# A change to a kernel

A Trainium2 kernel in raw Bass. Each change is traced through the code before it is run; then its result is given, and at the end why.

## The kernel

This version passes the check below. Parts that the changes do not touch are left out, as marked.

~~~python
from contextlib import ExitStack
import concourse.bass as bass
from concourse import mybir
F32 = mybir.dt.float32
F32R = mybir.dt.float32r
ALU = mybir.AluOpType
ACT = mybir.ActivationFunctionType
X = mybir.AxisListType.X
ds = bass.ds
P = 128
B, T, D = 2, 512, 1024
S = 1024
DC = D // P
TT = T // P
H0, KV0, HD0 = 32, 8, 32
R0 = H0 // KV0
H1, KV1, HD1 = 32, 4, 128
R1 = H1 // KV1
S1 = S + T
# ... lines 20 to 26 left out
SCALE0 = 1.0 / float(HD0) ** 0.5
# ... lines 28 to 41 left out
UT = C0 // 2
GT = R0 * UT
NT0 = KV0 * GT
NK0 = 3 * HD0
# ... lines 46 to 48 left out
NACC = 96
X_WO0, X_B0, X_WO1, X_BW = 0, 8, 9, 41
NA = 45
NDONE = 7 * 11
NEV = 40
SLOT_S, SLOT_C, SLOT_E, SLOT_V, SLOT_A, SLOT_F, NSLOT = 0, 2, 4, 6, 8, 12, 16
STAGE = ([SLOT_C, SLOT_C + 1, SLOT_E, SLOT_E + 1]
         + [SLOT_S, SLOT_S + 1, SLOT_E, SLOT_E + 1, SLOT_V, SLOT_V + 1, SLOT_C, SLOT_C + 1] * 2
         + [SLOT_A + i for i in range(4)] + [SLOT_F + i for i in range(4)])
NST = len(STAGE)
ST_K0, ST_K1, ST_V1, ST_KV1 = 0, 4, 12, 20
PT1 = 3
NPT = 3
# ... lines 62 to 68 stand in the diff
NDV = 33
def block_program(nc, x_in, ctxT, w_kv0, w_kv1, wq0, wo0, lnw, wbase, bbase, a0, b0, wr0,
                  wq1, wo1, aw, bw, wr1, keysT, out):
    ctx = ExitStack()
    with ctx:
        def sb(name, shape, dt, stack=ctx):
            return stack.enter_context(nc.sbuf_tensor(name, shape, dt))
        def sem(name):
# ... lines 77 to 83 stand in the diff
        act = sb("act", [P, DC, T], F32)
        xn = act[:, :, :].rearrange("p (t a) n -> p t (a n)", t=TT)
# ... lines 86 to 91 stand in the diff
        ah = sb("ah", [P, 2, T], F32R)
        al = sb("al", [P, 2, T], F32R)
        sgh, sgl = ah, al
        ident = sb("ident", [P, P], F32)
        lnw_sb = sb("lnw_sb", [P, DC], F32)
        wr0_raw = sb("wr0_raw", [P, DC, E0], F32)
        wr1_raw = sb("wr1_raw", [P, DC, RD1], F32)
        wrp = [sb(f"wrp{i}", [P, DC, RM], F32R) for i in range(2)]
        keys_sb = sb("keys_sb", [RM, E1], F32)
        neghalf = sb("neghalf", [P, TT], F32)
        stats = sb("stats", [P, TT, 12], F32)
        mv = sb("mv", [P, TT, 2], F32)
        halfsum = sb("halfsum", [P, TT, 2], F32)
        nmean = sb("nmean", [P, TT], F32)
        sqsum = sb("sqsum", [P, TT], F32)
        ve = sb("ve", [P, TT], F32)
        rstd = sb("rstd", [P, TT], F32)
        nmax = sb("nmax", [P, 2, TT], F32)
        rs = sb("rs", [P, 2, TT, R0], F32)
        rinv = sb("rinv", [P, 2, TT], F32)
        pv = sb("pv", [P, TT, 14], F32)
        m8 = sb("m8", [P, TT, 8], F32)
        rp = sb("rp", [P, TT, 8], F32)
        mr = sb("mr", [P, TT, 14], F32)
        ex0 = sb("ex0", [P, TT, E0], F32)
        comb = sb("comb", [P, TT, E0], F32)
# ... lines 118 to 123 stand in the diff
        with ExitStack() as part:
            ex = sb("ex", [P, RX0, 2 * T], F32, part)
        xh = sb("xh", [P, DC, T], F32R)
        xl = sb("xl", [P, DC, T], F32R)
        with ExitStack() as part:
            v0h = sb("v0h", [P, C0, KV0 * HD0], F32R, part)
            v0l = sb("v0l", [P, C0, KV0 * HD0], F32R, part)
            with ExitStack() as inner:
                ch = sb("ch", [P, DC, S], F32R, inner)
                cl = sb("cl", [P, DC, S], F32R, inner)
                craw = sb("craw", [P, 2, S], F32, inner)
                stx = sb("stx", [P, 4, T], F32R, inner)
            with ExitStack() as inner:
                kp = sb("kp", [P, 3, S], F32R, inner)
                qp = sb("qp", [P, 3, R0, T], F32R, inner)
                qh = sb("qh", [P, KV0, T], F32R, inner)
                ql = sb("ql", [P, KV0, T], F32R, inner)
                vx = sb("vx", [P, 2, C0, HD0], F32, inner)
                esum = sb("esum", [P, R0, 2 * T], F32, inner)
        with ExitStack() as part:
            e1 = sb("e1", [P, 2 * TT, S1], F32, part)
            qwh2 = sb("qwh2", [P, DC, P], F32R, part)
            qwl2 = sb("qwl2", [P, DC, P], F32R, part)
            ph1 = sb("ph1", [P, PT1, T], F32R, part)
            pl1 = sb("pl1", [P, PT1, T], F32R, part)
            k1h = sb("k1h", [P, S1], F32R, part)
            k1l = sb("k1l", [P, S1], F32R, part)
            v1h = sb("v1h", [P, C1, P], F32R, part)
            v1l = sb("v1l", [P, C1, P], F32R, part)
            q1h = sb("q1h", [P, 2, T], F32R, part)
            q1l = sb("q1l", [P, 2, T], F32R, part)
            rb1 = sb("rb1", [P, T], F32, part)
        with ExitStack() as part:
            bias_sb = sb("bias_sb", [P, D], F32, part)
            gwide0 = sb("gwide0", [P, TT, P], F32, part)
            logT = sb("logT", [RM, T], F32, part)
        with ExitStack() as part:
            sc1 = sb("sc1", [P, TT, E1], F32, part)
            sc2 = sb("sc2", [P, TT, E1], F32, part)
            sc3 = sb("sc3", [P, TT, E1], F32, part)
            ex1 = sb("ex1", [P, TT, E1], F32, part)
            m16 = sb("m16", [P, TT, 16], F32, part)
            q16T = sb("q16T", [RM, T], F32, part)
            gwide1 = sb("gwide1", [P, TT, N1], F32, part)
        ps = ctx.enter_context(nc.psum_tensor("ps", [P, 8, 512], F32))
# ... lines 169 to 173 left out
        OB0, RB0 = 6, 7
        st_bank = lambda c: 3 + c % 3
# ... lines 176 to 209 left out
        q_packed = [[sem(f"q_packed{i}{j}") for j in range(R0)] for i in range(2)]
# ... lines 211 to 213 left out
        m_stored = sem("m_stored")
        m_packed = [sem(f"m_packed{i}") for i in range(2)]
        vx_ready = sem("vx_ready")
        ones0_laid = sem("ones0_laid")
        ones_laid = sem("ones_laid")
        s0_ready = sem("s0_ready")
        mx0_done = sem("mx0_done")
        nm_hi = sem("nm_hi")
        nm_found = sem("nm_found")
        nm_less = sem("nm_less")
        nm_lo = sem("nm_lo")
        st_ready = sem("st_ready")
# ... lines 226 to 232 stand in the diff
        s_ready = sem("s_ready")
        mx_done = sem("mx_done")
        e_done = sem("e_done")
        rinv_done = sem("rinv_done")
        inv1_stored = sem("inv1_stored")
        rb1_landed = sem("rb1_landed")
        t_ready = sem("t_ready")
        p_hi = sem("p_hi")
        p_lo = sem("p_lo")
        p_used = sem("p_used")
        act_done = sem("act_done")
        ff_pe = sem("ff_pe")
# ... lines 245 to 250 left out
        dve_steps = sem("dve_steps")
# ... lines 252 to 254 left out
        block = ctx.enter_context(nc.Block())
        def G(b, w):
            return b * NG + (w + 1 + 2)
        def tile1(b, h, j, t):
            return b * NTILE + h * (R1 * TT) + (j * TT + t)
        def chunk1(b, h, j, c):
            return b * NCHUNK + h * (R1 * C1) + (j * C1 + c)
        def unit1(b, h, j):
            return b * NU + h * R1 + j
        def tile0(b, g, j, u):
            return b * NT0 + (g * GT + u * R0 + j)
        def chunk0(b, g, j, u, i):
# ... lines 267 to 272 stand in the diff
            return g == KV0 - 1 or (g == KV0 - 2 and u >= 2)
        def item0(b, g, k):
            return b * (KV0 * NI0) + (g * NI0 + k)
        def item_bank(g, k):
            n = g * NI0 + k
            return SB0 + n % 2 if n < NE0 else SB0 + (n - NE0) % 3
        def ahead0(g, i):
            places = [2 * i + 12, 2 * i + 13]
            return [(g + 1 + k // NI0, k % NI0) for k in places if g + 1 + k // NI0 < KV0]
        def early0(n):
            if n < 2 * GT:
                return [(0, n)]
            if n == 2 * GT + 3:
                return [(1, 0)]
            return [(1, n - 2 * GT - 4)] if n > 2 * GT + 4 else []
# ... lines 288 to 305 left out
        def stage(i):
# ... lines 307 to 311 left out
            if slot < SLOT_E:
                k = slot - SLOT_C
                return craw[:, k, 0:T].bitcast(F32R), craw[:, k, T:2 * T].bitcast(F32R)
# ... lines 315 to 321 left out
            if slot >= SLOT_F:
                k = slot - SLOT_F
                return e1[:, TT + k, 0:T].bitcast(F32R), e1[:, TT + k, T:2 * T].bitcast(F32R)
# ... lines 325 to 327 left out
        def _(sp):
            def wait(semaphore, value):
                sp.wait_ge(semaphore, value)
                sp.sem_inc(sp_steps, 1)
            sp.sem_inc(out_stored, 16)
            for b in range(B):
                def load_g(w, src, cols=D, extra=0, of=b):
                    wait(g_lo, of * NG + extra + (w + 1))
                    sp.dma_start(graw[:, w % 2, 0:cols], src).then_inc(g_landed[w % 2], 16)
                def load_q(u, src):
                    wait(q_lo, u + 1)
                    sp.dma_start(qraw[:, :, :], src).then_inc(q_landed, 16)
                def rows(w, c, lo=0, n=D):
                    return w[c * P:(c + 1) * P, lo:lo + n]
                def wq0_tile(g):
                    return wq0.rearrange("(c p) n -> p c n", p=P)[:, :, ds(g * P, P)]
                def wq1_tile(n):
                    return wq1.rearrange("(c p) n -> p c n", p=P)[:, :, ds(n * P, P)]
                def load_ctx(pas, c, of=b):
                    if c >= 2:
                        wait(ctx_lo, of * (2 * DC) + (pas * DC + c - 1))
                    sp.dma_start(craw[:, c % 2, :], ctxT[ds(of, 1), c * P:(c + 1) * P, :].rearrange("a p s -> p (a s)")).then_inc(ctx_landed[c % 2], 16)
                def load_x(t):
                    sp.dma_start(x[:, t, :], x_in[ds(b, 1), t * P:(t + 1) * P].rearrange("a p d -> p (a d)")).then_inc(x_landed[t], 16)
                if b > 0:
                    wait(out_stored, b * (TT * 16) + 16)
                    load_x(0)
                    load_x(1)
                for c in range(DC):
# ... lines 357 to 359 left out
                    if b == 0 and c == 1:
                        sp.dma_start(lnw_sb[:, :], lnw).then_inc(const_dma, 16)
                        sp.dma_start(wr0_raw[:, :, :], wr0.rearrange("(c p) e -> p c e", p=P)).then_inc(const_dma, 16)
                        sp.dma_start(wr1_raw[:, :, :], wr1.rearrange("(c p) e -> p c e", p=P)).then_inc(const_dma, 16)
                        wait(dve_c, 4)
                        for row in (0, RL):
                            sp.dma_start(keys_sb[row:row + RD1, :], keysT).then_inc(const_dma, 16)
                    if 2 <= c < 6 and (b == 0 or c >= 4):
                        load_x(c - 2)
                def store(i, acc, dst_h, dst_l):
                    wait(acc_evac, b * NACC + (acc + 2))
                    high, low = stage(i)
                    sp.dma_start(dst_h, high.bitcast(F32)).then_inc(st_done[STAGE[i]], 16)
                    sp.dma_start(dst_l, low.bitcast(F32)).then_inc(st_done[STAGE[i]], 16)
                def wait_stores(first, last):
                    for slot in sorted(set(STAGE[first:last])):
                        wait(*stored(b, max(i for i in range(first, last) if STAGE[i] == slot)))
                def k0_dst(part, i):
                    return k0s[ds(b, 1), part, (i // 2) * P:(i // 2 + 1) * P, (i % 2) * T:(i % 2 + 1) * T].rearrange("a p s -> p (a s)")
                def k1_dst(part, h, s0):
                    return k1s[ds(b, 1), part, h, :, s0:s0 + T].rearrange("a p s -> p (a s)")
                def v1_dst(part, c):
                    return v1s[ds(b, 1), part, c].rearrange("a p n -> p (a n)")
# ... lines 383 to 387 left out
                load_g(G_Q0 + 3, wq0_tile(3))
                def pack_k(g):
                    for r in range(3):
                        sp.dma_start(kp[r * HD0:(r + 1) * HD0, g % 3, :].bitcast(F32),
                                     k0s[ds(b, 1), r // 2, g * HD0:(g + 1) * HD0, :].rearrange("a p s -> p (a s)")).then_inc(k_packed[g % 2], 16)
                def pack_q(g, j):
                    for r in range(3):
                        sp.dma_start(qp[r * HD0:(r + 1) * HD0, g % 3, j, :].bitcast(F32),
                                     (qh, ql)[r % 2][j * HD0:(j + 1) * HD0, g, :].bitcast(F32)).then_inc(q_packed[g % 2][j], 16)
                def pack_max(g):
                    wait(nm_lo, b * KV0 + g + 1)
                    sp.dma_start(max0s[ds(b, 1), g].rearrange("a k (n t) -> n (a k) t", t=TT), nmp[:, :, :].bitcast(F32)).then_inc(m_stored, 16)
# ... lines 400 to 405 stand in the diff
                pack_k(1)
                wait(acc_evac, b * NACC + (A_Q0 + 2))
                for j in range(R0):
                    pack_q(0, j)
                load_g(G_Q0 + 4, wq0_tile(4))
                wait(acc_evac, b * NACC + (A_Q0 + 3))
                for j in range(R0):
                    pack_q(1, j)
                for g in range(5, KV0):
                    load_g(G_Q0 + g, wq0_tile(g))
                load_g(G_WO0, rows(wo0, 0))
                pack_max(0)
                load_g(G_WO0 + 1, rows(wo0, 1))
                wait(acc_evac, b * NACC + (A_Q0 + 9))
                for g in range(KV0):
                    if g + 2 < KV0:
                        if g > 0:
                            wait(st_ready, chunk0(b, g, 0, 0, 0))
# ... lines 424 to 437 stand in the diff
                    load_ctx(1, c - 2)
                load_ctx(1, 6)
                load_g(G_K1, rows(w_kv1, 0, 0, 512), 512)
                load_ctx(1, 7)
                for c in range(1, DC):
                    load_g(G_K1 + c, rows(w_kv1, c, 0, 512), 512)
                load_g(G_A0, a0.rearrange("(c p) n -> p c n", p=P))
                load_g(G_BASE, rows(wbase, 0))
                for i in range(8):
                    store(ST_K1 + i, A_K1 + i, k1_dst(0, i // 2, (i % 2) * T), k1_dst(1, i // 2, (i % 2) * T))
                    if i == 3:
                        load_g(G_BASE + 1, rows(wbase, 1))
# ... lines 450 to 454 left out
                def load_k1(h, lo, hi):
                    for part, dst in ((0, k1h), (1, k1l)):
                        sp.dma_start(dst[:, lo:hi].bitcast(F32), k1s[ds(b, 1), part, ds(h, 1), :, lo:hi].rearrange("a h p s -> p (a h s)")).then_inc(k1_landed, 16)
                def load_v1(h, lo, hi):
                    for part, dst in ((0, v1h), (1, v1l)):
                        sp.dma_start(dst[:, lo:hi, :].bitcast(F32), v1s[ds(b, 1), part, lo:hi, :, ds(h * HD1, HD1)].rearrange("a c p n -> p (a c) n")).then_inc(v1_landed, 16)
# ... lines 461 to 484 left out
                def load_wo1(h, c):
                    load_g(G_WO1 + c, wo1[ds(h * (R1 * HD1) + c * P, P), :], extra=h * DC)
                def store_inv1(u, j):
                    wait(rinv_done, u + 1)
                    sp.dma_start(inv1s[ds(u, 1), :].rearrange("a (p t) -> p (a t)", p=P), rinv[:, j % 2, :]).then_inc(inv1_stored, 16)
                def load_inv1(u):
                    wait(act_done, u + 1)
                    wait(inv1_stored, u * 16 + 16)
                    sp.dma_start(rb1[:, :], inv1s[ds(u, 1), :].to_broadcast([P, T])).then_inc(rb1_landed, 16)
                for h in range(KV1):
                    load_wo1(h, 0)
                    load_wo1(h, 1)
                    for j in range(R1):
# ... lines 498 to 503 left out
                        if j == R1 - 2 and h + 1 < KV1:
                            wait(s_ready, tile1(b, h + 1, 0, 0))
# ... lines 506 to 509 left out
                    if h + 1 < KV1:
                        wait(p_used, chunk1(b, h + 1, 0, 0) + NUSED)
# ... lines 512 to 519 left out
                if b + 1 < B:
                    wait(p_used, chunk1(b, KV1 - 1, R1 - 1, C1 - 1) + (1 + NUSED))
# ... lines 522 to 524 left out
                def store_out(t):
                    wait(acc_evac, b * NACC + (A_BW + 2 * t + 3))
                    sp.dma_start(out[ds(b, 1), t * P:(t + 1) * P].rearrange("a p d -> p (a d)"), x[:, t, :]).then_inc(out_stored, 16)
                store_out(0)
                for t in range(1, 3):
                    if b + 1 < B:
# ... lines 531 to 534 left out
            sp.wait_ge(out_stored, B * (TT * 16) + 16)
        @block.tensor
        def _(pe):
# ... lines 538 to 541 left out
            pe.sem_inc(g_used, 2)
            pe.sem_inc(p_used, NUSED)
            pe.sem_inc(qt_done, 1)
            for b in range(B):
                def wait_acc(n):
                    pe.wait_ge(acc_evac, b * NACC + (n + 1))
                def gemm(w0, extra, acc, chunks, before=None):
                    n = len(chunks)
                    for c in range(n):
                        s = (w0 + c) % 2
                        for wait in chunks[c][0]:
                            wait()
# ... lines 554 to 564 left out
                def evacuated(n, extra=0):
                    def wait(k):
                        pe.wait_ge(acc_evac, b * NACC + extra + (n + k + 2))
                    return wait
                def kv0_bank(c, s, k):
                    if k < 4:
                        w = slice((k // 2) * P, (k // 2 + 1) * P)
                        m = slice((k % 2) * T, (k % 2 + 1) * T)
# ... lines 573 to 589 left out
                def split_x(p):
                    def wait(c):
                        pe.wait_ge(xt_lo, b * (4 * DC) + (p * DC + c + 1))
                    return wait
# ... lines 594 to 637 left out
                def scores0(g, j, u):
                    if j == 0 and u == 0:
                        pe.wait_ge(m_packed[g % 2], b * (KV0 // 2 * 16) + (g // 2 + 1) * 16)
                    for i in range(2):
                        c, n = 2 * u + i, chunk0(b, g, j, u, i)
                        pe.wait_ge(exp0_done, n + 1)
                        pe.matmul(ps[:, st_bank(n - 2 * b * NT0), :], kp[0:NK0 + 2, g % 3, c * P:(c + 1) * P],
                                  qp[0:NK0 + 2, g % 3, j, :], start=True, stop=True).then_inc(st_ready, 1)
                def strip(j):
                    return slice(j * HD0, (j + 1) * HD0)
                def pv0(g, u, i):
                    first, last = u == 0 and i == 0, u == UT - 1 and i == 1
                    if first:
                        pe.wait_ge(vx_ready, b * KV0 + g + 1)
                        pe.wait_ge(ones0_laid, 1)
# ... lines 653 to 666 stand in the diff
                    pe.wait_ge(pair_added, R0 * (pair0(b, g, p) + 1))
# ... lines 668 to 674 stand in the diff
                                           start=p == 0 and i == 0, stop=p == 1 and i == 1, skip_group_check=True)
                    mm.then_inc(pair_used, 1)
                wait_acc(A_Q0 + 8)
                for g in range(KV0):
                    for i in range(GT):
                        u, j = divmod(i, R0)
                        scores0(g, j, u)
                        if g + 1 < KV0:
                            stream0(ahead0(g, i))
                        if g == KV0 - 2 and i == 15:
                            pair_sums(g, 0)
                        if j == R0 - 1 and (g > 0 or u > 0):
                            for half in range(2):
                                pv0(*((g, u - 1) if u > 0 else (g - 1, UT - 1)), half)
# ... lines 689 to 691 left out
                            pair_sums(g - 1, 1)
                for i in range(2):
                    pv0(KV0 - 1, UT - 1, i)
                def out_bank(sh, sl):
                    def bank(c, s, k):
                        w = slice((k // 2) * P, (k // 2 + 1) * P)
                        m = slice((k % 2) * 512, (k % 2 + 1) * 512)
                        return [(ps[:, k, :], sh(c)[:, w], sl(c)[:, w], gh[:, s, m], gl[:, s, m], True, True)]
                    return bank
                def split_act(i, extra=0):
                    return [lambda: pe.wait_ge(a_lo, b * NA + extra + (i + 1))]
                ring_bank = out_bank(lambda c: ah[:, c % 2, :], lambda c: al[:, c % 2, :])
                def output0_read(k):
# ... lines 705 to 711 stand in the diff
                    m = slice((k % 2) * T, (k % 2 + 1) * T)
                    return [(ps[:, k, :], gh[:, s, w], gl[:, s, w], ch[:, c, m], cl[:, c, m], True, True)]
                gemm(G_K1, 0, A_K1, [(ctx_chunk(1, c), k1_bank) for c in range(DC)], evacuated(A_WO0))
                transpose_x(1, evacuated(A_K1))
                def router(p):
                    for c in range(DC):
                        split_x(p)(c)
                        w = wrp[p // 2][:, c, :]
                        pe.matmul(ps[0:RM, ROUTER, :], w, xh[:, c, :], start=c == 0, stop=False)
                        mm = pe.matmul(ps[0:RM, ROUTER, :], w, xl[:, c, :], start=False, stop=c == DC - 1)
                    mm.then_inc(ff_pe, 1)
                router(1)
# ... lines 724 to 860 left out
        def _(sc):
            def hi(o, i, scale=1.0):
                return sc.activation(o, i, ACT.Copy, scale=scale)
            sc.sem_inc(e_done, 2)
            sc.sem_inc(exp0_done, 3)
            for b in range(B):
# ... lines 867 to 897 left out
                g_split(G_Q0)
                for k in range(8):
                    evac(k, stage(ST_K0 + k)[0] if k < 4 else v0h[:, 2 * k - 8:2 * k - 6, :].rearrange("p a n -> p (a n)"), F_KV0, G_KV0 + 7)
                g_split(G_Q0 + 1)
                xt_split(0)
                for i in range(ST_K0, ST_K1):
                    sc.wait_ge(*stored(b, i))
                for g in range(KV0):
                    sc.wait_ge(g_used, G(b, G_Q0 + g))
                    hi(qh[:, g, :], ps[:, g, :], SCALE0).then_inc(ev_hi, 1)
                    g_split(G_Q0 + g + 2)
                def q_evac(h, j, o, scale):
# ... lines 910 to 925 stand in the diff
                def p_split(n, bank, o, slot, slots):
# ... lines 927 to 941 stand in the diff
                    a_split(c, G_WO0 + c)
                    ctx_split(1, c - 2)
                ctx_split(1, 6)
                g_split(G_K1)
                ctx_split(1, 7)
                for c in range(1, DC):
                    g_split(G_K1 + c)
                g_split(G_A0)
                for k in range(8):
                    wait_slot(sc, b, ST_K1 + k)
                    evac(k, stage(ST_K1 + k)[0], F_K1, G_K1 + 7)
                g_split(G_BASE)
                xt_split(1)
                sc.wait_ge(ff_dve, b * NFD + 2)
                sc.activation(ex0[:, :, :], comb[:, :, :], ACT.Exp).then_inc(ff_act, 1)
                sc.wait_ge(g_used, G(b, G_A0))
                sc.copy(act[:, 1, :], ps[:, LOW0, :]).then_inc(ff_act, 1)
# ... lines 959 to 979 left out
                for h in range(KV1):
                    def exp1(j, t):
                        sc.wait_ge(mx_done, tile1(b, h, j, t) + 1)
                        k = s_bank(j, t)
                        sc.activation(e1[:, (j % 2) * TT + t, :], ps[:, k:k + 3, :].rearrange("p a n -> p (a n)"),
                                      ACT.Exp, bias=nmax[:, j % 2, t:t + 1], accum_out=rs[:, j % 2, t, 0:1]).then_inc(e_done, 1)
# ... lines 986 to 1024 left out
                for c in range(2, DC):
                    g_split(G_Z + c)
                    if c == 4:
                        sc.wait_ge(ff_dve, b * NFD + 6)
                        sc.activation(ex1[:, :, :], sc3[:, :, :], ACT.Exp).then_inc(ff_act, 1)
                    if c == 6:
                        sc.wait_ge(ff_pe, b * NFP + 6)
                        for k in range(ZB):
                            cp = sc.copy(act[:, ZB + k, :], ps[:, GATE1[k], :])
# ... lines 1034 to 1041 left out
        def _(po):
            po.sem_inc(g_lo, 2)
            po.sem_inc(q_lo, 1)
            po.memset(neghalf[:, :], -0.5).then_inc(pool_c, 1)
            po.memset(ones0[:, :], 1.0).then_inc(ones0_laid, 1)
            po.memset(ident[:, :], 0.0).then_inc(pool_c, 1)
            po.wait_ge(pool_c, 2)
            po.affine_select(out=ident[:, :], in_=ident[:, :], compare_op=ALU.not_equal, fill=1.0, base=0,
                             pattern=[[-1, P]], channel_multiplier=1).then_inc(const_ready, 1)
            for b in range(B):
                def lo(o, i, h):
                    return po.tensor_tensor(o, i, h.bitcast(F32), ALU.subtract)
                def g_split(w, extra=0):
                    po.wait_ge(g_hi, b * NG + extra + (w + 1))
# ... lines 1056 to 1058 left out
                def q_split(u):
                    po.wait_ge(q_hi, u + 1)
                    lo(qws[u % 2][1][:, :, :], qraw[:, :, :], qws[u % 2][0][:, :, :]).then_inc(q_lo, 1)
                def inv_root(i):
                    po.wait_ge(ln_dve, b * NLN + (i + 1))
                    po.tensor_tensor(rstd[:, :], ve[:, :], neghalf[:, :], ALU.pow).then_inc(ln_pool, 1)
                def ctx_split(pas, c):
                    if b == 0 and pas == 0 and c == 0:
                        return
                    if b == 0 and pas == 0 and c == 1:
                        po.wait_ge(ctx_lo, 1)
                        po.sem_inc(pool_steps, 1)
                    po.wait_ge(ctx_hi, b * (2 * DC) + (pas * DC + c + 1))
# ... lines 1072 to 1077 left out
                def lay_values(g):
                    if g > 1:
                        po.wait_ge(pv0_done, round0(b, g - 1, 0, 0))
                        po.sem_inc(pool_steps, 1)
                    own = slice(g * HD0, (g + 1) * HD0)
                    po.tensor_tensor(vx[:, g % 2, :, :], v0h[:, :, own].bitcast(F32), v0l[:, :, own].bitcast(F32), ALU.add).then_inc(vx_ready, 1)
                for w in range(G_Q0, G_Q0 + 4):
                    g_split(w)
                po.wait_ge(ev_hi, b * NEV + (V_Q0 + 1))
                po.sem_inc(pool_steps, 1)
                po.wait_ge(g_lo, G(b, G_Q0 + 3))
                po.sem_inc(pool_steps, 1)
                po.memset(kp[NK0:NK0 + 2, :, :].bitcast(F32), 1.0).then_inc(ones_laid, 1)
                po.wait_ge(ones_laid, b + 1)
                po.sem_inc(pool_steps, 1)
                lay_values(0)
                lay_values(1)
                for w in range(G_Q0 + 4, G_WO0 + 2):
                    g_split(w)
                def add_pair(g, p):
                    if pair0(b, g, p) > 0:
                        po.wait_ge(pair_used, pair0(b, g, p))
# ... lines 1100 to 1109 stand in the diff
                for g in range(KV0):
                    if 0 < g < KV0 - 1:
# ... lines 1112 to 1121 stand in the diff
                        scale0(KV0 - 1)
                    ctx_split(1, c - 2)
                ctx_split(1, 6)
                g_split(G_K1)
                ctx_split(1, 7)
                for c in range(1, DC):
                    g_split(G_K1 + c)
                    if c == 3:
                        inv_root(2)
                po.wait_ge(xn_ready, b * (4 * TT) + 2 * TT)
                po.wait_ge(bias_landed, b * 16 + 16)
                for t in range(TT):
                    add = po.tensor_tensor(x[:, t, :], x[:, t, :], bias_sb[:, :], ALU.add)
                add.then_inc(bias_added, 1)
# ... lines 1136 to 1142 left out
                for h in range(KV1):
# ... lines 1144 to 1146 left out
                    for c in range(R1):
                        g_split(G_WO1 + c, h * DC)
                        po.wait_ge(a_hi, b * NA + h * R1 + (X_WO1 + c + 1))
# ... lines 1150 to 1156 left out
        def _(v):
            v.sem_inc(p_lo, NPT)
            v.sem_inc(acc_evac, 1)
            v.sem_inc(act_done, 1)
            v.sem_inc(qt_lo, 1)
            v.sem_inc(mx0_done, 3)
# ... lines 1163 to 1175 left out
            for b in range(B):
                links = [0]
                def link(ins):
# ... lines 1179 to 1181 left out
                    v.sem_inc(dve_steps, 1)
# ... lines 1183 to 1196 left out
                def norm(p):
                    row_stats(x, p == 0)
                    v.tensor_scalar(ve[:, :], mv[:, :, 1], EPS, None, ALU.add).then_inc(ln_dve, 1)
# ... lines 1200 to 1209 left out
                    link(v.tensor_tensor(ve[:, :], ve[:, :], mv[:, :, 1], ALU.add))
                    v.tensor_scalar(ve[:, :], ve[:, :], EPS, None, ALU.add).then_inc(ln_dve, 1)
# ... lines 1212 to 1225 left out
                def add_banks(phase, w_last, ph_extra=0, w_extra=0):
                    for k in range(8):
                        wait_bank(v, b, phase, k, w_last, ph_extra, w_extra)
                        xs = x[:, k // 2, (k % 2) * 512:(k % 2 + 1) * 512]
                        v.tensor_tensor(xs, ps[:, k, :], xs, ALU.add).then_inc(acc_evac, 1)
                def add_last():
                    def center(t):
                        added(A_WO1 + 8 * (KV1 - 1) + 2 * t + 2)
                        v.sem_inc(dve_steps, 1)
                        v.tensor_scalar(nmean[:, t:t + 1], halfsum[:, t, 0:1], halfsum[:, t, 1:2], -1.0 / D, ALU.add, ALU.mult).then_inc(ln_mean, 1)
                    for k in range(8):
# ... lines 1237 to 1239 left out
                        v.scalar_tensor_tensor(out=xs, in0=ps[:, k, :], scalar=1.0, in1=xs, op0=ALU.mult, op1=ALU.add,
# ... lines 1241 to 1244 left out
                def norm_last():
                    v.wait_ge(ln_sq, b * TT + TT)
                    v.sem_inc(dve_steps, 1)
                    v.tensor_scalar(ve[:, :], sqsum[:, :], 1.0 / D, EPS, ALU.mult, ALU.add).then_inc(ln_dve, 1)
                    v.wait_ge(ln_pool, b * NLN + NLN)
                    for t in range(TT):
                        v.tensor_scalar(xn[:, t, :], x[:, t, :], nmean[:, t:t + 1], rstd[:, t:t + 1], ALU.add, ALU.mult).then_inc(xn_ready, 1)
# ... lines 1252 to 1264 left out
                def max0(g, k):
                    j, t, half = k // (2 * TT), k // 2 % TT, k % 2
                    v.wait_ge(s0_ready, b * (2 * NT0) + (g * 2 * GT + k + 1))
                    v.tensor_reduce(half0[:, j, t, half:half + 1], ps[:, item_bank(g, k), :], X, ALU.max).then_inc(mx0_done, 1)
                def join_max0(g):
                    v.wait_ge(mx0_done, item0(b, g, 2 * GT) + 3)
                    v.sem_inc(dve_steps, 1)
                    halves = half0[:, :, :, :].rearrange("p j t a -> p (j t) a")
                    high = nmp[:, 0:R0, :].rearrange("p j t -> p (j t)")
# ... lines 1274 to 1276 left out
                    v.sem_inc(dve_steps, 1)
                    v.tensor_reduce(nm0[:, :, 1], high.bitcast(F32).unsqueeze(2), X, ALU.max, negate=True).then_inc(nm_less, 1)
                    v.wait_ge(nm_found, b * KV0 + g + 1)
                    v.sem_inc(dve_steps, 1)
                    v.wait_ge(nm_less, b * KV0 + g + 1)
                    v.sem_inc(dve_steps, 1)
                    v.tensor_reduce(nmp[:, R0:2 * R0, :].rearrange("p j t -> p (j t)").bitcast(F32), nm0[:, :, :], X, ALU.add).then_inc(nm_lo, 1)
                def stream0(items):
                    for g, k in items:
                        max0(g, k)
                        if k == 2 * GT - 1:
# ... lines 1288 to 1294 left out
                def q_evac(i, j, o, scale, h):
                    v.wait_ge(qt_hi, i + 1)
                    scaled_lo(o, ps[:, q_bank(j), :], scale, h).then_inc(qt_lo, 1)
                def p_split(n, bank, o, h, slot):
                    v.wait_ge(p_hi, n + 1)
                    lo(o[:, slot, :], ps[:, bank, :], h[:, slot, :]).then_inc(p_lo, 1)
                def invert(u, o, i, exps):
                    v.wait_ge(e_done, exps)
                    v.reciprocal(o, i).then_inc(rinv_done, 1)
                def scale_out(u, o, rb, n):
                    v.wait_ge(p_used, n + (1 + NUSED))
                    v.wait_ge(rb1_landed, u * 16 + 16)
# ... lines 1307 to 1325 stand in the diff
                invert0(KV0 - 1)
                for c in range(2, DC):
                    a_split(c, X_WO0 + c)
                add_banks(F_WO0, G_WO0 + 7)
                added(A_WO0 + 8)
                norm(1)
                for k in range(8):
                    evac(k, V_K1 + k, *reversed(stage(ST_K1 + k)))
                xt_split(1)
                v.wait_ge(ff_pe, b * NFP + 1)
                v.tensor_copy(logT[:, :], ps[0:RM, ROUTER, :]).then_inc(ff_dve, 1)
                v.wait_ge(ff_pe, b * NFP + 2)
                routed = ps[:, ROUTED, :].rearrange("p (t e) -> p t e", t=TT)
                link(v.tensor_copy(comb[:, :, :], routed[:, :, 0:E0]))
                link(v.tensor_tensor(comb[:, :, :], routed[:, :, RL:RL + E0], comb[:, :, :], ALU.add))
                link(v.tensor_reduce(t4[:, 0, :], comb[:, :, :], X, ALU.max))
                v.tensor_tensor(comb[:, :, :], comb[:, :, :], t4[:, 0, :].unsqueeze(2).to_broadcast([P, TT, E0]), ALU.subtract).then_inc(ff_dve, 1)
                v.wait_ge(ff_act, b * NFA + 1)
                link(v.tensor_reduce(t4[:, 1, :], ex0[:, :, :], X, ALU.add))
                link(v.reciprocal(t4[:, 2, :], t4[:, 1, :]))
                link(v.tensor_tensor(pv[:, :, 0:E0], ex0[:, :, :], t4[:, 2, :].unsqueeze(2).to_broadcast([P, TT, E0]), ALU.mult))
# ... lines 1347 to 1349 left out
                v.tensor_tensor(t4[:, 3, :], m8[:, :, 0], m8[:, :, 1], ALU.add)
# ... lines 1351 to 1354 left out
                v.reciprocal(t4[:, 0, :], t4[:, 3, :])
                link(v.tensor_tensor(ex0[:, :, :], mr[:, :, 0:E0], pv[:, :, 0:E0], ALU.not_equal))
                link(v.tensor_tensor(comb[:, :, :], ex0[:, :, :], pv[:, :, 0:E0], ALU.mult))
                link(v.scalar_tensor_tensor(out=comb[:, :, :], in0=comb[:, :, :], scalar=GAIN0, in1=t4[:, 0, :].unsqueeze(2).to_broadcast([P, TT, E0]),
                                            op0=ALU.mult, op1=ALU.mult))
                v.tensor_copy(gwide0[:, :, :].rearrange("p t (e r) -> p (t e) r", r=RK0),
                              comb[:, :, :].rearrange("p t e -> p (t e)").unsqueeze(2).to_broadcast([P, TT * E0, RK0])).then_inc(ff_dve, 1)
# ... lines 1362 to 1426 left out
                v.tensor_tensor(sc3[:, :, :], sc1[:, :, :], m16[:, :, 0:1].to_broadcast([P, TT, E1]), ALU.subtract).then_inc(ff_dve, 1)
                v.wait_ge(ff_act, b * NFA + 3)
                link(v.tensor_tensor(sc1[:, :, :], ex1[:, :, :], sc2[:, :, :], ALU.mult))
                link(v.tensor_reduce(t4[:, 0, :], sc1[:, :, :], X, ALU.add))
                link(v.reciprocal(t4[:, 1, :], t4[:, 0, :]))
                link(v.scalar_tensor_tensor(out=sc1[:, :, :], in0=sc1[:, :, :], scalar=GAIN1, in1=t4[:, 1, :].unsqueeze(2).to_broadcast([P, TT, E1]),
                                            op0=ALU.mult, op1=ALU.mult))
                v.tensor_copy(gwide1[:, :, :].rearrange("p t (e r) -> p (t e) r", r=RK1),
                              sc1[:, :, :].rearrange("p t e -> p (t e)").unsqueeze(2).to_broadcast([P, TT * E1, RK1])).then_inc(ff_dve, 1)
# ... lines 1436 to 1448 left out
def _layout(np, a):
    t = lambda w: np.ascontiguousarray(w.T)
    return {
        "x_in": a["x"],
        "ctxT": np.ascontiguousarray(a["ctx_4096"].transpose(0, 2, 1)),
        "w_kv0": np.concatenate([a["L0_xattn_wk"].T, a["L0_xattn_wv"].T], axis=1),
# ... lines 1455 to 1470 left out
def kernel(**inputs):
# ... lines 1472 to 1477 left out
    for name, a in _layout(_np, {k: _np.asarray(v) for k, v in inputs.items()}).items():
        a = _np.ascontiguousarray(a)
        arrays[f"in_{name}_dram"] = a
        args.append(nc.dram_tensor(f"in_{name}_dram", a.shape, _mybir.dt.from_np(a.dtype), kind="ExternalInput").ap())
    args.append(nc.dram_tensor("out_0_dram", (B, T, D), _mybir.dt.float32, kind="ExternalOutput").ap())
# ... lines 1483 to 1485 left out
~~~

## The check

Each version is built for the chip and then run in the instruction-level simulator with its race detector on. The run must end, and the outputs must be finite and agree with the reference within bounds. A version can fail by a data race, a semaphore race, a deadlock, NaN or inf, wrong values, a read of memory that it has not written, or a refusal by the build. The simulator fills memory that was never written with NaN and refuses most reads of bytes that still belong to an earlier tile. The race detector takes semaphore waits and drains, with what follows from them, as order. Queue order serves between TensorE's matmuls and transposes, except in the row-tile case below; on another engine it does not order a compute instruction's write after an earlier compute instruction's read, whatever the distance. It also counts as data races, when nothing orders them, two engines on one PSUM bank and 32-partition quadrant, reads included; two matmuls from different row tiles of one tiling mode into one bank and quadrant; and two Pool instructions in which different Q7 cores both read or both write the same 16 partitions, the cores being counted from each operand's start partition. A wait on an engine's compute instruction covers its earlier compute instructions. Most reads of SBUF or PSUM bytes last written under another tensor's name are refused, padding included.

## Change 1, to the kernel above

~~~diff
--- before.py
+++ after.py
@@ -62,7 +62,7 @@
 NUSED = 4
 KVL = 8 * 16
 LAG1 = 2
-RX0 = 8
+RX0, RE0 = 8, 11
 NI0 = 2 * GT
 NE0 = 44
 NPAIR = 2 * (KV0 - 2) + 1
@@ -77,7 +77,9 @@
             return ctx.enter_context(nc.semaphore(name))
         k0s = nc.dram_tensor("k0s", [B, 2, KV0 * HD0, S], F32).ap()
         k1s = nc.dram_tensor("k1s", [B, 2, KV1, P, S1], F32).ap()
+        sum0s = nc.dram_tensor("sum0s", [B, KV0, R0 * T], F32).ap()
         max0s = nc.dram_tensor("max0s", [B, KV0, 2 * R0, T], F32).ap()
+        inv0s = nc.dram_tensor("inv0s", [B, KV0, R0 * T], F32).ap()
         inv1s = nc.dram_tensor("inv1s", [B * H1, T], F32).ap()
         v1s = nc.dram_tensor("v1s", [B, 2, C1, P, KV1 * HD1], F32).ap()
         x = sb("x", [P, TT, D], F32)
@@ -86,6 +88,8 @@
         graw = sb("graw", [P, 2, D], F32)
         gh = sb("gh", [P, 2, D], F32R)
         gl = sb("gl", [P, 2, D], F32R)
+        with ExitStack() as part:
+            more0 = sb("more0", [P, RE0 - RX0, 2 * T], F32, part)
         qraw = sb("qraw", [P, DC, P], F32)
         qwh = sb("qwh", [P, DC, P], F32R)
         qwl = sb("qwl", [P, DC, P], F32R)
@@ -118,6 +122,9 @@
         half0 = sb("half0", [P, R0, TT, 2], F32)
         nm0 = sb("nm0", [P, R0 * TT, 2], F32)
         nmp = sb("nmp", [P, 2 * R0, TT], F32R)
+        row0 = sb("row0", [P, T], F32)
+        sum0 = sb("sum0", [P, R0 * T // P], F32)
+        inv0 = sb("inv0", [P, R0 * T // P], F32)
         rb0 = sb("rb0", [P, T], F32)
         ones0 = sb("ones0", [P, HD0], F32)
         t4 = sb("t4", [P, 4, TT], F32)
@@ -226,7 +233,12 @@
         exp0_done = sem("exp0_done")
         pv0_done = sem("pv0_done")
         o0_free = sem("o0_free")
+        row0_out = sem("row0_out")
+        sum0_stored = sem("sum0_stored")
+        sum0_landed = sem("sum0_landed")
         inv0_done = sem("inv0_done")
+        inv0_stored = sem("inv0_stored")
+        rb0_landed = sem("rb0_landed")
         pair_added = sem("pair_added")
         pair_used = sem("pair_used")
         act0_done = sem("act0_done")
@@ -267,6 +279,11 @@
             return 2 * tile0(b, g, j, u) + i
         def round0(b, g, u, i):
             return b * (KV0 * C0) + g * C0 + 2 * u + i
+        def room0(g, j, u):
+            n = (g * GT + u * R0 + j) % RE0
+            if n < RX0:
+                return ex[:, n, :]
+            return more0[:, n - RX0, :]
         def pair0(b, g, p):
             return b * NPAIR + 2 * g + p
         def direct0(g, u):
@@ -400,6 +417,23 @@
                     wait(m_stored, (b * KV0 + g + 1) * 16)
                     sp.dma_start(qp[NK0:NK0 + 2, g % 3, :, :].rearrange("r j n -> r (j n)").bitcast(F32),
                                  max0s[ds(b, 1), g].rearrange("a (r j) n -> (a r) (j n)", r=2)).then_inc(m_packed[g % 2], 16)
+                def store_sums(g):
+                    wait(row0_out, b * KV0 + g + 1)
+                    for j in range(R0):
+                        sp.dma_start(sum0s[ds(b, 1), g, j * T:(j + 1) * T], row0[j * HD0:j * HD0 + 1, :]).then_inc(sum0_stored, 16)
+                def load_sums(g):
+                    wait(sum0_stored, (b * KV0 + g + 1) * 64)
+                    sp.dma_start(sum0[:, :], sum0s[ds(b, 1), g, :].rearrange("a (p n) -> (a p) n", p=P)).then_inc(sum0_landed, 16)
+                def store_inverses(g):
+                    wait(inv0_done, b * KV0 + g + 1)
+                    sp.dma_start(inv0s[ds(b, 1), g, :].rearrange("a (p n) -> (a p) n", p=P), inv0[:, :]).then_inc(inv0_stored, 16)
+                def load_inverses(g):
+                    wait(inv0_stored, (b * KV0 + g + 1) * 16)
+                    if g > 0:
+                        wait(act0_done, b * KV0 + g)
+                    for j in range(R0):
+                        sp.dma_start(rb0[j * HD0:(j + 1) * HD0, :],
+                                     inv0s[ds(b, 1), g, j * T:(j + 1) * T].to_broadcast([HD0, T])).then_inc(rb0_landed, 16)
                 wait_stores(ST_K0, ST_K1)
                 wait(acc_evac, b * NACC + (A_KV0 + 9))
                 pack_k(0)
@@ -424,14 +458,24 @@
                         pack_k(g + 2)
                         for j in range(R0):
                             pack_q(g + 2, j)
+                    if g > 0:
+                        store_sums(g - 1)
+                        load_sums(g - 1)
+                        store_inverses(g - 1)
                     if g + 1 < KV0:
                         pack_max(g + 1)
-                    else:
+                    if g > 0:
+                        load_inverses(g - 1)
+                    if g + 1 == KV0:
                         load_g(G_WO0 + 2, rows(wo0, 2))
                         load_g(G_WO0 + 3, rows(wo0, 3))
                 wait(pv0_done, round0(b, KV0 - 1, UT - 1, 1) + 1)
                 load_ctx(1, 0)
                 load_ctx(1, 1)
+                store_sums(KV0 - 1)
+                load_sums(KV0 - 1)
+                store_inverses(KV0 - 1)
+                load_inverses(KV0 - 1)
                 sp.dma_start(bias_sb[:, :], bbase.rearrange("(a d) -> a d", a=1).to_broadcast([P, D])).then_inc(bias_landed, 16)
                 for c in range(4, DC):
                     load_g(G_WO0 + c, rows(wo0, c))
@@ -653,14 +697,14 @@
                         if b * KV0 + g > 0:
                             pe.wait_ge(o0_free, b * KV0 + g)
                     if first and direct0(g, u):
-                        pe.wait_ge(inv0_done, b * KV0 + g)
+                        pe.wait_ge(row0_out, b * KV0 + g)
                     pe.wait_ge(exp0_done, chunk0(b, g, R0 - 1, u, i) + 4)
                     for j in range(R0):
-                        e = ex[:, (tile0(b, g, j, u) - b * NT0) % RX0, i * T:(i + 1) * T]
+                        e = room0(g, j, u)[:, i * T:(i + 1) * T]
                         mm = pe.matmul(ps[strip(j), OB0, :], vx[:, g % 2, 2 * u + i, :], e, start=first, stop=last, skip_group_check=True)
                     if direct0(g, u):
                         for j in range(R0):
-                            e = ex[:, (tile0(b, g, j, u) - b * NT0) % RX0, i * T:(i + 1) * T]
+                            e = room0(g, j, u)[:, i * T:(i + 1) * T]
                             mm = pe.matmul(ps[strip(j), RB0, :], ones0[:, :], e, start=first, stop=last, skip_group_check=True)
                     mm.then_inc(pv0_done, 1)
                 def pair_sums(g, p):
@@ -668,7 +712,7 @@
                     if p == 0:
                         pe.wait_ge(ones0_laid, 1)
                         if b * KV0 + g > 0:
-                            pe.wait_ge(inv0_done, b * KV0 + g)
+                            pe.wait_ge(row0_out, b * KV0 + g)
                     for i in range(2):
                         for j in range(R0):
                             mm = pe.matmul(ps[strip(j), RB0, :], ones0[:, :], esum[:, j, i * T:(i + 1) * T],
@@ -705,7 +749,7 @@
                     if k == OB0:
                         pe.wait_ge(o0_free, b * KV0 + KV0)
                     if k == RB0:
-                        pe.wait_ge(inv0_done, b * KV0 + KV0)
+                        pe.wait_ge(row0_out, b * KV0 + KV0)
                 gemm(G_WO0, 0, A_WO0, [(split_act(X_WO0 + c), ring_bank) for c in range(DC)], output0_read)
                 def k1_bank(c, s, k):
                     w = slice((k // 2) * P, (k // 2 + 1) * P)
@@ -910,16 +954,16 @@
                     sc.wait_ge(qt_done, head1(b, h, j) + 2)
                     hi(o, ps[:, q_bank(j), :], scale).then_inc(qt_hi, 1)
                 def exp0(g, j, u):
-                    n = tile0(b, g, j, u) - b * NT0
-                    row = g * UT + u - 2
-                    if row >= 0:
+                    user = g * GT + u * R0 + j - RE0
+                    if user >= 0:
+                        row, head = divmod(user, R0)
                         sc.wait_ge(pv0_done, round0(b, *divmod(row, UT), 1) + 1)
-                    if row >= 0 and not direct0(*divmod(row, UT)):
-                        sc.wait_ge(pair_added, R0 * pair0(b, row // UT, row % UT // 2) + j + 1)
+                        if not direct0(*divmod(row, UT)):
+                            sc.wait_ge(pair_added, R0 * pair0(b, row // UT, row % UT // 2) + head + 1)
                     for i in range(2):
                         c = chunk0(b, g, j, u, i)
                         sc.wait_ge(st_ready, c + 1)
-                        sc.activation(ex[:, n % RX0, i * T:(i + 1) * T], ps[:, st_bank(c - 2 * b * NT0), :], ACT.Exp).then_inc(exp0_done, 1)
+                        sc.activation(room0(g, j, u)[:, i * T:(i + 1) * T], ps[:, st_bank(c - 2 * b * NT0), :], ACT.Exp).then_inc(exp0_done, 1)
                 def out0(g):
                     sc.wait_ge(pv0_done, round0(b, g, UT - 1, 1) + 1)
                     sc.copy(act[:, g, :], ps[:, OB0, :]).then_inc(o0_free, 1)
@@ -927,15 +971,26 @@
                     sc.wait_ge(t_ready, n + 1)
                     sc.wait_ge(p_used, n + (1 + NUSED - slots))
                     hi(o[:, slot, :], ps[:, bank, :]).then_inc(p_hi, 1)
+                def sums0(g):
+                    if direct0(g, UT - 1):
+                        sc.wait_ge(pv0_done, round0(b, g, UT - 1, 1) + 1)
+                    else:
+                        sc.wait_ge(pair_used, pair0(b, g, 1) + 1)
+                    if b * KV0 + g > 0:
+                        sc.wait_ge(sum0_stored, (b * KV0 + g) * 64)
+                    sc.copy(row0[:, :], ps[:, RB0, :]).then_inc(row0_out, 1)
                 for g in range(KV0):
                     for i in range(GT):
                         exp0(g, i % R0, i // R0)
                         if i == 4 and g > 0:
                             out0(g - 1)
+                        if g > 0 and i == (4 if direct0(g - 1, UT - 1) else 8):
+                            sums0(g - 1)
                 for t in range(2):
                     sc.wait_ge(act0_done, b * KV0 + t + 1)
                     a_split(t, G_WO0 + t)
                 out0(KV0 - 1)
+                sums0(KV0 - 1)
                 for c in range(2, DC):
                     g_split(G_WO0 + c)
                     sc.wait_ge(act0_done, b * KV0 + c + 1)
@@ -1100,10 +1155,9 @@
                         po.sem_inc(pool_steps, 1)
                     for j in range(R0):
                         po.wait_ge(exp0_done, chunk0(b, g, j, 2 * p + 1, 1) + 4)
-                        one, two = [ex[:, (tile0(b, g, j, u) - b * NT0) % RX0, :] for u in (2 * p, 2 * p + 1)]
-                        po.tensor_tensor(esum[:, j, :], one, two, ALU.add).then_inc(pair_added, 1)
+                        po.tensor_tensor(esum[:, j, :], room0(g, j, 2 * p), room0(g, j, 2 * p + 1), ALU.add).then_inc(pair_added, 1)
                 def scale0(g):
-                    po.wait_ge(inv0_done, b * KV0 + g + 1)
+                    po.wait_ge(rb0_landed, (b * KV0 + g + 1) * 64)
                     po.sem_inc(pool_steps, 1)
                     po.wait_ge(o0_free, b * KV0 + g + 1)
                     po.tensor_tensor(act[:, g, :], act[:, g, :], rb0[:, :], ALU.mult).then_inc(act0_done, 1)
@@ -1112,10 +1166,10 @@
                         lay_values(g + 1)
                     if g < KV0 - 1:
                         add_pair(g, 0)
+                    if g < KV0 - 2:
+                        add_pair(g, 1)
                     if g > 0:
                         scale0(g - 1)
-                    if g < KV0 - 2:
-                        add_pair(g, 1)
                 for c in range(2, DC):
                     g_split(G_WO0 + c)
                     if c == 2:
@@ -1307,19 +1361,13 @@
                     v.tensor_tensor(o.rearrange("p (t n) -> p t n", t=TT), ps[:, PVB, :].rearrange("p (t n) -> p t n", t=TT),
                                     rb.rearrange("p (n t) -> p t n", t=TT), ALU.mult).then_inc(act_done, 1)
                 def invert0(g):
-                    if direct0(g, UT - 1):
-                        v.wait_ge(pv0_done, round0(b, g, UT - 1, 1) + 1)
-                    else:
-                        v.wait_ge(pair_used, pair0(b, g, 1) + 1)
-                    v.sem_inc(dve_steps, 1)
-                    if g > 0:
-                        v.wait_ge(act0_done, b * KV0 + g)
-                    v.reciprocal(rb0[:, :], ps[:, RB0, :]).then_inc(inv0_done, 1)
+                    v.wait_ge(sum0_landed, (b * KV0 + g + 1) * 16)
+                    v.reciprocal(inv0[:, :], sum0[:, :]).then_inc(inv0_done, 1)
                 for g in range(KV0):
                     for i in range(GT):
                         if g + 1 < KV0:
                             stream0(ahead0(g, i))
-                        if g > 0 and i == (4 if direct0(g - 1, UT - 1) else 8):
+                        if g > 0 and i == 13:
                             invert0(g - 1)
                 for t in range(2):
                     a_split(t, X_WO0 + t)
~~~

### Trace

1. The hunks in order, with R0=4, C0=8, UT=4, GT=16:
- `RE0 = 11`.
- DRAM scratch `sum0s` and `inv0s`.
- `more0` in its own stack just before `qraw`.
- `row0`, `sum0`, `inv0` in SBUF.
- Five semaphores: `row0_out`, `sum0_stored`, `sum0_landed`, `inv0_stored`, `rb0_landed`.
- `room0`, which picks `ex` or `more0`.
- Four SP helpers, called in the loop and after it.
- PE waits move from `inv0_done` to `row0_out`; PE operands use `room0`.
- Scalar: `exp0` reuse waits, plus `sums0`.
- Pool: `add_pair` operands, the `scale0` wait, and the order of `add_pair(g, 1)`.
- Vector: `invert0` on `sum0`, now at i == 13.

2. Space. `more0` is 3*1024*4 = 12288 bytes. Its stack closes before `qraw`, `qwh`, `qwl` (4096 each, 12288 in all), so it overlays exactly those. Net growth is `row0` 2048 + 64 + 64 = 2176 bytes. The fixed large tensors are x 16384, act 16384, g 24576, q 12288, ah/al 8192, xh/xl 32768: 110592. The largest overlay is 102 KiB (`e1` with its neighbours; the v0/kp/qp/esum branch is also 16 + 86). That gives 215040, and the listed small ones add about 4400. `E0`, `E1`, `RD1`, `RM` are left out. With `RM` 64, `RD1` 32, `E0` 14 and `E1` 256, about 7040 more, the new total is near 228700 against 224 KiB = 229376. The old total already passed 208 KiB, so that figure cannot be the bound here. Tight, and not shown to overflow.

3. Does `more0` collide with `qraw`/`qwh`/`qwl`? Those belong to the layer-1 query weights (`load_q`). The printed SP stream has no `load_q` call before the layer-0 loop; the calls lie in omitted lines. If they follow it, SP has already waited `pv0_done` for the last round, and `load_inverses(7)` waits `act0_done` 7, which covers Pool's earlier `add_pair` reads. For b=1, the first `more0` write comes at tile 8 behind `st_ready`, after all PE work of b=0, which itself consumed the splits. Every room has both halves written by `exp0` under its own name before a read.

4. Room reuse. Tile n takes slot n % 11. Tile 11 (u=2, j=3) has user=0, row 0, head 0: it waits `pv0_done` 2 and `pair_added` 1. Tile 16 (g=1) has user 5: row 1, head 1, `pair_added` 2. Tile 127 has user 116: row 29, group 7, direct, so `pv0_done` alone. Both readers of the old tile are covered, since `pv0_done` rides on the last matmul, after the direct sums too.
Progress: `pv0` of row r is issued after `scores0` of tile 4r+7, whose second chunk needs the exp of tile 4r+6. That exp waits row (4r-5)//4 = r-2, already issued. No cycle.

5. `sums0`. It reads bank `RB0`=7 after `pair_used` for pair (g,1), or after the last `pv0_done` when direct. All four strips are written, 32 rows each. PE's next writer of bank 7 waits `row0_out`: in `pair_sums` p=0, in `pv0` for g=7, and in `output0_read`. Group 6's direct part accumulates on `pair_sums(6, 0)`, issued at i == 15 before `pv0(6, 2)`, which waited. No bank overlap remains, and Vector no longer reads the bank.
Does Scalar block at i == 8? It has finished exp through tile 8 (chunk 17), so PE may issue through chunk 20, tile 10's first half. `pair_sums(g-1, 1)` must therefore be issued by i = 9. Its condition is left out. The removed Vector wait stood at the same i == 8, and a similarly shallow max ring bounded it there. The direct case closes: `pv0(6, 3)` is issued at i=3, and Scalar waits at i=4.

6. Row path values. `store_sums(g)` issues four DMAs of 16, and `load_sums` waits (g+1)*64, the full count. The Trainium skill's DMA page says only the full count means the data has landed; no later store on this semaphore starts before that wait, so partial counts cannot mix. `rb0_landed` is waited at 64 per group, and the next group's loads wait `act0_done`. `sum0` is [128,16], 2048 values in linear order; `inv0` returns in the same order, and each j slice is broadcast to its 32 partitions. The values are unchanged.

7. Overwrites.
- `row0`: Scalar waits `sum0_stored` at 64 per earlier group.
- `sum0`: `load_sums(g)` follows SP's wait on `inv0_done` for g-1 in `store_inverses(g-1)`.
- `inv0`: `invert0(g)` waits `sum0_landed`, issued after SP waited `inv0_stored` for g-1.
- `rb0`: `act0_done` for g > 0; for b=1, g=0 the batch boundary orders it, since b=0's output used `act`.
- `sum0s` and `inv0s` are indexed by b and g, and each is read after its store's semaphore.

8. SP order as a deadlock question. In trip g, `store_inverses(g-1)` now stands ahead of `pack_max(g+1)`. It needs `invert0(g-1)` at Vector i=13 of group g, so PE must reach i=13 of g. The items there belong to group g+2 (places 38, 39, k=6, 7) and need `pack_k(g + 2)`, which SP issued earlier in that trip. `pack_max(g+1)` itself needs item 31 of g+1, at i=9, earlier on Vector. PE first needs `m_packed` for g+1 at `scores0(g+1, 0, 0)`, after i=15. `store_sums(g-1)` needs only Scalar i=8. No cycle at g=1 or g=6. At g=7 Vector has no stream and goes straight to `invert0(6)`.

9. Pool order. In trip g: `lay_values(g+1)`, both `add_pair`, then `scale0(g-1)`, which waits for the inverse chain of group g. Neither `pack_max` nor that chain needs a later Pool instruction. `add_pair(g, 1)` needs the exps of row 3 and `pair_sums(g, 0)`, which waits `row0_out` for g-1, Scalar i=8. Running it ahead of `scale0` frees rooms earlier: tile 3 of g+1 needs row 2 of g.

10. The tail. Scalar waits `act0_done` 1 and 2 (long satisfied), then `out0(7)`, `sums0(7)`. SP has loaded ctx 0 and 1 without waits, then does the four transfers; Vector reaches `invert0(7)` after two `a_split`. `load_inverses(7)` needs `scale0(6)`, in Pool trip 7. Pool's `scale0(7)` follows `g_split(G_WO0+2)`, whose load SP issued in trip 7. Scalar waits `act0_done` 8 only at c=7. It closes.

11. Operands: Scalar reads PSUM and writes SBUF fp32; Vector's reciprocal is SBUF to SBUF; no DMA or Pool instruction touches PSUM. All legal.

12. Weighing: no fault follows from the printed lines. Riskiest is the `more0` overlay, ordered by `exp0`'s `st_ready` wait and SP's `pv0_done` and `act0_done` waits; next are the unseen PE slot of `pair_sums(g-1, 1)` and the SBUF total. A pass is forecast.

Verdict before the run: it passes the check (chance of passing: 82 in 100).

### Result

The version passed the check. It also gave the right result on a Trainium2 chip.

## Why change 1 passed

A near version deadlocked:

~~~text
DeadlockException: Deadlock detected!
simulate(): machine quiescent with 19 timeline(s) still parked — deadlock:
  core 0 I-23811: parked on SemWait { wait: SyncWait { sync_type: semaphore, id: 178, ant_name: Some("st_ready"), wait_mode: sem_ge_imm, wait_value: Some(241), wait_reg: None }, receive_overhead_ns: 8 }
  core 0 I-29197: parked on SemWait { wait: SyncWait { sync_type: semaphore, id: 187, ant_name: Some("rb0_landed"), wait_mode: sem_ge_imm, wait_value: Some(448), wait_reg: None }, receive_overhead_ns: 8 }
[cut]
~~~

From that version to this one:

~~~diff
--- before.py
+++ after.py
@@ -985,5 +985,5 @@
                         if i == 4 and g > 0:
                             out0(g - 1)
-                        if g > 0 and i == 8:
+                        if g > 0 and i == (4 if direct0(g - 1, UT - 1) else 8):
                             sums0(g - 1)
                 for t in range(2):
~~~

The tightest place is the turn to group 7. Group 7 sums directly, so PE's `pv0(7, 0, 0)` waits `row0_out` at 7 before it overwrites bank `RB0`. PE issues it at i=7, before `scores0` of tile 8. `sums0(6)` must therefore run on Scalar before Scalar needs that tile.

The line `i == (4 if direct0(g - 1, UT - 1) else 8)` does this. `direct0(6, 3)` is true, so `sums0(6)` follows exp tile 4. Its own wait, the `pv0_done` of `pv0(6, 3)`, is met by PE at i=3, so nothing circular is left.

With `i == 8`, Scalar runs `exp0(7, 0, 2)` first. That is tile 7*16 + 8 = 120, chunk 240, which waits `st_ready` 241, as the message prints. PE, likely parked at `row0_out` 7 (its line is cut), never issues chunk 240, and `sums0(6)` stands behind the parked exp. The `rb0_landed` 448 = 7*64 wait is Pool's `scale0(6)`, starved downstream.

The rule comes from the code: each engine's program reaches its waits in written order. The earlier groups do not have this `pv0` wait; theirs is in `pair_sums(g, 0)`.

The trace in hindsight. The forecast was right. Step 5 decided it, in part: it gave the supply side, "`pv0(6, 3)` is issued at i=3, and Scalar waits at i=4", and named the `row0_out` wait of group 7. It did not place that wait at PE i=7, before tile 8, which is why a slot before i=8 is needed; step 4's progress check left the wait out too, and step 12 ranked `more0` riskiest.

Step 8, "`store_sums(g-1)` needs only Scalar i=8": at g=7 it is i=4. Step 8, "PE must reach i=13 of g": at g=6 `ahead0(6, 13)` is empty, and the last streamed items come at i=9. Step 9, "the inverse chain of group g": the chain that `scale0(g-1)` waits for in trip g is that of group g-1, `rb0_landed` at (b * KV0 + g) * 64.

Steps 2, 3 and 5 leaned on left-out sizes, `load_q` calls and the slot of `pair_sums(g-1, 1)`; the pass settles these for this build.

To carry over. When a PSUM evacuation moves to another engine's in-order loop, place it ahead of the first instruction there that depends on work PE issues after its wait for that evacuation. Check separately the groups where PE's wait sits elsewhere.
